# A change to a kernel

A Trainium2 kernel in raw Bass. Each change is traced through the code before it is run; then its result is given, and at the end why.

## The reference

~~~python
import numpy as np
import jax
import jax.numpy as jnp
def _softmax(x, axis=-1):
    return jax.nn.softmax(x, axis=axis)
def _gelu(x):
    return jax.nn.gelu(x, approximate=True)
def _silu(x):
    return jax.nn.silu(x)
def _sigmoid(x):
    return jax.nn.sigmoid(x)
def _layernorm(x, axis=-1, eps=1e-05):
    m = jnp.mean(x, axis=axis, keepdims=True)
    v = jnp.var(x, axis=axis, keepdims=True)
    return (x - m) / jnp.sqrt(v + eps)
def _scatter_add(tgt, idx, src, axis=0):
    return tgt.at[idx].add(src)
def _segment_sum(src, seg, n):
    return jax.ops.segment_sum(src, seg, n)
kernel_name = 'mk_gnn_resnorm_d2_gnn_r16_cf1a6d'
def setup_inputs(seed: int=0):
    np.random.seed(seed)
    _w = jnp.asarray
    def _rec_inputs():
        import jax
        import jax.numpy as jnp
        _gk = jax.random.key(seed)
        x = -0.000202 + 1 * jax.random.normal(jax.random.fold_in(_gk, 1), (6250, 128), jnp.float32)
        src = jax.random.randint(jax.random.fold_in(_gk, 2), (200000,), 0, 6250, jnp.int32)
        dst = jax.random.randint(jax.random.fold_in(_gk, 3), (200000,), 0, 6250, jnp.int32)
        _o = jnp.argsort(dst, stable=True)
        src = src[_o]
        dst = dst[_o]
        edge_type_8 = jax.random.randint(jax.random.fold_in(_gk, 13), (200000,), 0, 8, jnp.int32)
        node_type_4 = jax.random.randint(jax.random.fold_in(_gk, 14), (6250,), 0, 4, jnp.int32)
        return (x, src, dst, edge_type_8, node_type_4)
    x, src, dst, edge_type_8, node_type_4 = _rec_inputs()
    def _L0_gnn_setup():
        import jax, jax.numpy as jnp
        import numpy as np
        N_NODES = 3125
        N_EDGES = 37500
        D = 128
        key = jax.random.key(seed)
        k1, k2, k3, k4, k5 = jax.random.split(key, 5)
        x = jax.random.normal(k1, (N_NODES, D), dtype=jnp.float32)
        W = jax.random.normal(k2, (D, 2 * D), dtype=jnp.float32) * (1.0 / np.sqrt(2 * D))
        b = jax.random.normal(k3, (D,), dtype=jnp.float32) * 0.01
        src = jax.random.randint(k4, (N_EDGES,), 0, N_NODES, dtype=jnp.int32)
        dst = jax.random.randint(k5, (N_EDGES,), 0, N_NODES, dtype=jnp.int32)
        return {'x': x, 'W': W, 'b': b, 'src': src, 'dst': dst}
    _L0_gnn_all = _L0_gnn_setup()
    _L0_gnn_in = {k: v for k, v in _L0_gnn_all.items() if k in ('W', 'b')}
    del _L0_gnn_all
    def _L1_gnn_setup():
        import jax, jax.numpy as jnp
        import numpy as np
        import math
        HIDDEN = 128
        N_NODES = 3125
        N_EDGES = 50000
        N_NTYPES = 4
        N_ETYPES = 8
        def _type_matmul(h, W, types):
            out = jnp.zeros_like(h)
            for t in range(W.shape[0]):
                out = out + jnp.where((types == t)[:, None], h @ W[t], 0.0)
            return out
        def _sparse_softmax(scores, indices, n_segments):
            seg_max = jnp.maximum(jax.ops.segment_max(scores, indices, num_segments=n_segments), -1000000000.0)
            exp_s = jnp.exp(scores - seg_max[indices])
            seg_sum = jax.ops.segment_sum(exp_s, indices, num_segments=n_segments)
            return exp_s / (seg_sum[indices] + 1e-10)
        key = jax.random.key(seed)
        ks = jax.random.split(key, 10)
        x = jax.random.normal(ks[0], (N_NODES, HIDDEN), dtype=jnp.float32)
        edge_index = jax.random.randint(ks[1], (2, N_EDGES), 0, N_NODES, dtype=jnp.int64 if jax.config.read('jax_enable_x64') else jnp.int32)
        edge_type = jax.random.randint(ks[2], (N_EDGES,), 0, N_ETYPES, dtype=jnp.int32)
        node_type = jax.random.randint(ks[3], (N_NODES,), 0, N_NTYPES, dtype=jnp.int32)
        W_Q = jax.random.normal(ks[4], (N_NTYPES, HIDDEN, HIDDEN), dtype=jnp.float32) * 0.02
        W_K = jax.random.normal(ks[5], (N_NTYPES, HIDDEN, HIDDEN), dtype=jnp.float32) * 0.02
        W_V = jax.random.normal(ks[6], (N_NTYPES, HIDDEN, HIDDEN), dtype=jnp.float32) * 0.02
        W_edge = jax.random.normal(ks[7], (N_ETYPES, HIDDEN, HIDDEN), dtype=jnp.float32) * 0.02
        mu = jnp.ones((N_ETYPES,), dtype=jnp.float32)
        return {'x': x, 'edge_index': edge_index, 'edge_type': edge_type, 'node_type': node_type, 'W_Q': W_Q, 'W_K': W_K, 'W_V': W_V, 'W_edge': W_edge, 'mu': mu}
    _L1_gnn_all = _L1_gnn_setup()
    _L1_gnn_in = {k: v for k, v in _L1_gnn_all.items() if k in ('W_Q', 'W_K', 'W_V', 'W_edge', 'mu')}
    del _L1_gnn_all
    return {'x': x, 'src': src, 'dst': dst, 'edge_type_8': edge_type_8, 'node_type_4': node_type_4, 'L0_gnn_W': _L0_gnn_in['W'], 'L0_gnn_b': _L0_gnn_in['b'], 'L1_gnn_W_Q': _L1_gnn_in['W_Q'], 'L1_gnn_W_K': _L1_gnn_in['W_K'], 'L1_gnn_W_V': _L1_gnn_in['W_V'], 'L1_gnn_W_edge': _L1_gnn_in['W_edge'], 'L1_gnn_mu': _L1_gnn_in['mu']}
def reference(x, src, dst, edge_type_8, node_type_4, L0_gnn_W, L0_gnn_b, L1_gnn_W_Q, L1_gnn_W_K, L1_gnn_W_V, L1_gnn_W_edge, L1_gnn_mu):
    import jax
    import jax.numpy as jnp
    def _L0_gnn_ref(x, W, b, src, dst):
        import jax, jax.numpy as jnp
        import numpy as np
        N_NODES = 3125
        N_EDGES = 37500
        D = 128
        N = x.shape[0]
        neigh_sum = jax.ops.segment_sum(x[src], dst, num_segments=N)
        deg = jax.ops.segment_sum(jnp.ones_like(src, dtype=x.dtype), dst, num_segments=N)
        mean = neigh_sum / jnp.maximum(deg, 1.0)[:, None]
        neigh_agg = jnp.where(deg[:, None] > 0, mean, x)
        h = jnp.concatenate([x, neigh_agg], axis=-1)
        return jax.nn.relu(h @ W.T + b)
    def _L1_gnn_ref(x, edge_index, edge_type, node_type, W_Q, W_K, W_V, W_edge, mu):
        import jax, jax.numpy as jnp
        import numpy as np
        import math
        HIDDEN = 128
        N_NODES = 3125
        N_EDGES = 50000
        N_NTYPES = 4
        N_ETYPES = 8
        def _type_matmul(h, W, types):
            out = jnp.zeros_like(h)
            for t in range(W.shape[0]):
                out = out + jnp.where((types == t)[:, None], h @ W[t], 0.0)
            return out
        def _sparse_softmax(scores, indices, n_segments):
            seg_max = jnp.maximum(jax.ops.segment_max(scores, indices, num_segments=n_segments), -1000000000.0)
            exp_s = jnp.exp(scores - seg_max[indices])
            seg_sum = jax.ops.segment_sum(exp_s, indices, num_segments=n_segments)
            return exp_s / (seg_sum[indices] + 1e-10)
        N, d = x.shape
        scale = math.sqrt(d)
        src, dst = (edge_index[0], edge_index[1])
        Q = _type_matmul(x, W_Q, node_type)
        K = _type_matmul(x, W_K, node_type)
        V = _type_matmul(x, W_V, node_type)
        q_dst = Q[dst]
        k_src = K[src]
        k_t = _type_matmul(k_src, W_edge, edge_type)
        scores = jnp.sum(q_dst * k_t, axis=-1) / scale
        scores = scores * mu[edge_type]
        attn = _sparse_softmax(scores, dst, N)
        weighted_v = V[src] * attn[:, None]
        out = jax.ops.segment_sum(weighted_v, dst, num_segments=N)
        return out
    edge_index = jnp.stack([src, dst])
    x = _layernorm(x + _L0_gnn_ref(x, L0_gnn_W, L0_gnn_b, src, dst), axis=-1)
    x = _layernorm(x + _L1_gnn_ref(x, edge_index, edge_type_8, node_type_4, L1_gnn_W_Q, L1_gnn_W_K, L1_gnn_W_V, L1_gnn_W_edge, L1_gnn_mu), axis=-1)
    return x
_drawn_inputs = setup_inputs
def setup_inputs(seed=0):
    import zlib
    import numpy as np
    out = dict(_drawn_inputs(seed))
    spreads = {'L1_gnn_mu': (1.0, 0.6)}
    factors = {'L0_gnn_b': 8.0, 'L1_gnn_W_Q': 8.0, 'L1_gnn_W_K': 8.0, 'L1_gnn_W_edge': 8.0}
    for name, (base, spread) in spreads.items():
        noise = np.random.default_rng([zlib.crc32(name.encode()), seed]).standard_normal(out[name].shape)
        drawn = base * np.exp(spread * noise) if base else spread * noise
        out[name] = jnp.asarray(drawn.astype(out[name].dtype))
    for name, factor in factors.items():
        out[name] = (out[name] * factor).astype(out[name].dtype)
    return out
~~~

## The kernel

This version passes the check below. Parts that the changes do not touch are left out, as marked.

~~~python
from collections import namedtuple
from contextlib import ExitStack
import concourse.bass as bass
from concourse import mybir
ALU = mybir.AluOpType
ACT = mybir.ActivationFunctionType
AX = mybir.AxisListType.X
F32 = mybir.dt.float32
BF16 = mybir.dt.bfloat16
I32 = mybir.dt.int32
U32 = mybir.dt.uint32
P = 128
RUN = 8
COLS = 2 * RUN
# ... lines 15 to 17 left out
NW = 7
GCOLS = 18
HALF = 7
PERIOD = 2 * HALF + GCOLS
HOT_RING = 9
# ... lines 23 to 25 left out
FAR_PLACE = 2.0 ** 14
NONE = 1.0e9
# ... lines 28 to 34 stand in the diff
    NT = wq.shape[0]
    ET = we.shape[0]
    assert D == P and NT * D == 512 and ET * D == 1024
    TILES = -(-N // P)
    LAST = N - (TILES - 1) * P
# ... lines 40 to 46 left out
    CBLKS = -(-NCOLS // P)
    CFULL = E // P
    CTAIL = E - CFULL * P
    NAT = CBLKS * P
    NGR = NAT // PERIOD
    SLOTS = GCOLS * NW
# ... lines 53 to 58 left out
    ND = TILES
    RUNS = 3
# ... lines 61 to 70 left out
    with ExitStack() as ctx:
        def sb(name, shape, dt=F32):
            return ctx.enter_context(nc.sbuf_tensor(name, shape, dt))
        def sem(name):
            return ctx.enter_context(nc.semaphore(name))
        table = nc.dram_tensor("kv_table", (NPAD * ET, 2 * D), F32, kind="Internal").ap()
        table_rows = table.rearrange("(n e) c -> n (e c)", e=ET)
# ... lines 78 to 93 left out
        work = sb("work", [P, 2 * NAT + 2 * NT * D])
        ring = sb("ring", [P, 4 * COLS * 2 * D])
        stage = sb("stage", [P, 2], U32)
        identf = sb("identf", [P, P])
# ... lines 98 to 140 left out
        deg = sb("deg", [P, 2])
# ... lines 142 to 159 left out
        by_type = lambda t: t.rearrange("p (t d) -> p t d", d=D)
        ring_part = parts(ring, [0], 4 * COLS * 2 * D)
        wq_s, wk_s, wv_s = (by_type(ring_part(NT * D)) for _ in range(3))
        we_s = by_type(ring_part(ET * D))
        w0T = by_type(ring_part(2 * D))
        w0_s = ring_part(2 * D)
        x_tile = [ring_part(D) for _ in range(2)]
        acc_flat = ring_part((TILES + 1) * (D + 1))
        acc = acc_flat.rearrange("p (t c) -> p t c", c=D + 1)
        x_nat = acc_flat[:, 0:TILES * D].rearrange("p (t d) -> p t d", d=D)
        kv_rows = ring_part(ET * 2 * D).rearrange("p (e c) -> p e c", c=2 * D)
        tail_flat = ring_part(6 * D)
# ... lines 172 to 180 stand in the diff
        check_b = work[:, NAT:2 * NAT]
        nat_part = parts(picks, [0], TILES * P)
        lo_nat, key_nat, ids_nat = (nat_part(NAT) for _ in range(3))
        lo_i, key_i = lo_nat.bitcast(I32), key_nat.bitcast(I32)
# ... lines 185 to 188 left out
        hot_low = sums_part(HOT_RING * P // 2).bitcast(BF16).rearrange("p (r n) -> p r n", n=P)
        slot_rows = [sums_part(D + 1) for _ in range(2)]
# ... lines 191 to 197 stand in the diff
        kv_ring = [t.rearrange("p (j c) -> p j c", c=2 * D) for t in slot_flat]
        prob = later_part(COLS * P).rearrange("p (j w) -> p j w", w=P)
# ... lines 200 to 214 left out
        bank = [quads[i // 4][:, i % 4, :] for i in range(8)]
        far_scores = quads[1][:, 1:3, 0:P]
# ... lines 217 to 224 stand in the diff
        pads_ready = sem("pads_ready")
# ... lines 226 to 258 left out
        xT_ps = sem("xT_ps")
        xT_copied = sem("xT_copied")
        mean_ready = sem("mean_ready")
# ... lines 262 to 271 left out
        q_ps = sem("q_ps")
# ... lines 273 to 277 left out
        high_ps = sem("high_ps")
# ... lines 279 to 284 stand in the diff
        runs_ps = sem("runs_ps")
        runs_vec = sem("runs_vec")
# ... lines 287 to 348 left out
        def general_start(e):
            e.wait_ge(general_ready, 1)
            return general(e, 0, NAT), general(e, 1, GEN_PAIRS)
        def far_sweep(e, begin, body, end):
            e.wait_ge(general_ready, 1)
            tiles, runs = general(e, 2, FAR_TILES), general(e, 5, FAR_RUNS)
            with e.Fori(0, tiles) as i:
                begin(i)
                with e.Fori(0, runs) as c:
                    body(i * FAR_RUNS + c, c)
                end(i)
        CONSTS = 13
        key_j = check_a.bitcast(I32)[:, 0:KEY_W]
        PAIRS = [-(-(TILES - v) // 2) for v in range(2)]
        FILLS0 = -(-NBLK // SLOTS1)
        TABLES = 13
        KEY_BANK = (4, 5, 6, 4)
        PROB_BANK = (5, 6, 4, 5)
# ... lines 367 to 386 stand in the diff
        def load_columns(e, tile, dram, s):
# ... lines 388 to 399 left out
        def _(sp):
# ... lines 401 to 439 left out
            def load_x(t, k, rows=P):
                sp.dma_start(x_tile[k][0:rows, :], x[bass.ds(t * P, rows), :]).then_inc(x_loaded[k], 16)
                sp.dma_start(ntype_rows[k][:, 0:rows], ntype[bass.ds(t * P, rows)].rearrange("(a n) -> a n", a=1).broadcast_to([P, rows])
                             ).then_inc(types_loaded[k], 16)
            def store(tile):
                sp.wait_ge(x1_ready, tile.t + 1)
                sp.dma_start(x1_dram[bass.ds(tile.t * P + EDGE, P), :], x1_tile[tile.k]).then_inc(x1_stored[tile.k], 16)
# ... lines 447 to 454 stand in the diff
            for t in range(TILES):
# ... lines 456 to 468 stand in the diff
            sp.sem_inc(far_stored, 16)
            def begin(i):
                gate(sp, far_tiles_done, i + 1)
                at = i * FAR_TILE + EDGE
                sp.dma_start(far_q, q_dram[:, bass.ds(at, P)]).then_inc(far_loaded, 16)
                sp.dma_start(far_x1, x1_dram[bass.ds(at, P), :]).then_inc(far_loaded, 16)
            def end(i):
                gate(sp, far_y_ready, i + 1)
                sp.dma_start(y_dram[bass.ds(y_base + i * FAR_TILE, FAR_TILE), :], far_y[0:FAR_TILE, :]).then_inc(far_stored, 16)
            def load_moves(b, k, s):
                sp.dma_start(moves[k][1:4, :], digit_dram[:, bass.ds(b * BLOCK, BLOCK)]).then_inc(s, 16)
# ... lines 480 to 520 left out
        def _(pool):
# ... lines 522 to 527 left out
            pool.iota(part_i[:, :], pattern=[[0, 1]], base=0, channel_multiplier=1).then_inc(consts_ready, 1)
            pool.iota(small_i[:, :], pattern=[[1, 2 * P]], base=0, channel_multiplier=0).then_inc(consts_ready, 1)
            pool.iota(tile_i[:, :], pattern=[[1, NGR]], base=0, channel_multiplier=0).then_inc(consts_ready, 1)
            pool.memset(identf[:, :], 0.0).then_inc(pool_step, 1)
            pool.wait_ge(pool_step, 1)
            pool.affine_select(out=identf[:, :], in_=identf[:, :], compare_op=ALU.not_equal, fill=1.0, base=0,
                               pattern=[[-1, P]], channel_multiplier=1).then_inc(consts_ready, 1)
            pool.memset(onesf[:, :], 1.0).then_inc(consts_ready, 1)
            pool.memset(eps_col[:, :], LN_EPS).then_inc(consts_ready, 1)
            pool.memset(zeros[:, :], 0.0).then_inc(consts_ready, 1)
            pool.memset(x_parts[:, :, D:D + 1], 1.0).then_inc(consts_ready, 1)
            pool.memset(x_parts[:, :, TW - 1:TW], 0.0).then_inc(consts_ready, 1)
            pool.iota(key_j[:, :], pattern=[[1, KEY_W]], base=-MID, channel_multiplier=0).then_inc(consts_ready, 1)
            pool.memset(gen_rows[:, D:D + 1], 1.0).then_inc(consts_ready, 1)
            pool.iota(int_t[:, 1, 0:SLOTS], pattern=[[1, GCOLS], [0, NW]], base=2 * HALF, channel_multiplier=0).then_inc(consts_ready, 1)
            pool.dma_start(mu_b[:, :], mu.rearrange("(a d) -> a d", a=1).broadcast_to([P, ET])).then_inc(L["small"], 16)
            for c in range(TILES // 7):
                ts = slice(7 * c, 7 * c + 7)
                for r, at in enumerate((0, D + 1)):
# ... lines 547 to 551 left out
            with pool.Fori(0, cols) as c:
                gate(pool, gen_done, c + 1)
                pool.tensor_copy(stage[:, 0:1].bitcast(I32), src_n[:, bass.ds(c, 1)]).then_inc(gen_staged, 1)
# ... lines 555 to 604 left out
        def _(pe):
# ... lines 606 to 627 left out
            def slot_sum(i, h):
                if h == 0:
                    pe.wait_ge(picked_ready, i * GCOLS + (GCOLS + 2))
                    pe.wait_ge(slots_vec, i * 3 + 3)
                mm = pe.matmul(bank[2 + i % 2][0:SLOTS, 0:3 * D + 1], picked[:, i % 2, h, 0:SLOTS], x_parts[:, h, 0:3 * D + 1],
                               start=(h == 0), stop=(h == TILES - 1))
                if h == TILES - 1:
                    mm.then_inc(slots_ps, 1)
# ... lines 636 to 645 stand in the diff
                k = 2 * i + h
                pe.wait_ge(run_rows[k % RUNS], (k // RUNS + 1) * (16 * HALF))
                pe.wait_ge(belongs_ready, k + 1)
                if h == 0 and i == 0:
                    gate(pe, gen_done, cols + 1)
                elif h == 0:
                    pe.wait_ge(runs_vec, 3 * i)
                for j in range(HALF):
                    mm = pe.matmul(bank[4][:, 0:3 * D + 1], belongs[h][:, j, :], near[k % RUNS][:, j, 0:3 * D + 1],
# ... lines 655 to 668 stand in the diff
                pe.transpose(front(tile)[:, P:2 * P], mean_s, identf[:, :]).then_inc(meanT_ps, 1)
            def first_product(tile):
                pe.wait_ge(meanT_copied, tile.t + 1)
                if tile.t == 0:
                    pe.wait_ge(w0_ready, 1)
                at = front(tile)[:, 2 * P:3 * P]
                pe.matmul(at, xT, w0T[:, 0, :], start=True, stop=False)
                pe.matmul(at, meanT, w0T[:, 1, :], start=False, stop=True).then_inc(h_ps, 1)
            def transpose_typed(tile):
                pe.wait_ge(x1_ready, tile.t + 1)
                pe.wait_ge(kw_low, tile.t + 1)
                pe.transpose(bank[6][:, 0:P], x1_tile[tile.k], identf[:, :]).then_inc(x1T_ps, 1)
            def project_keys(tile, sums):
                pe.wait_ge(acc_added, sums)
                pe.wait_ge(typedT_ready, tile.t + 1)
                pe.wait_ge(kw_high, tile.t + 1)
                for t in range(NT):
                    mm = pe.matmul(bank[7][:, 0:P], wk_s[:, t, :], x1_typedT[:, t, :], start=(t == 0), stop=(t == NT - 1))
                mm.then_inc(k_ps, 1)
            def project_values(tile):
                for t in range(NT):
                    pe.matmul(bank[5][:, 0:P], x1_typedT[:, t, :], wv_s[:, t, :], start=(t == 0), stop=(t == NT - 1))
            def project_queries(tile):
                for t in range(NT):
                    mm = pe.matmul(bank[5][:, P:2 * P], wq_s[:, t, :], x1_typedT[:, t, :], start=(t == 0), stop=(t == NT - 1))
                mm.then_inc(q_ps, 1)
            def low_keys(tile):
                pe.wait_ge(weights_ready, ET)
                pe.wait_ge(kT_ready, tile.t + 1)
                pe.matmul(bank[6], kT, we_s[:, 0:4, :], start=True, stop=True).then_inc(low_ps, 1)
            def high_keys(tile):
                pe.matmul(bank[7], kT, we_s[:, 4:8, :], start=True, stop=True).then_inc(high_ps, 1)
            PICK_AT = [-(-c * TILES // GCOLS) for c in range(GCOLS)]
            RUN_AT = (2, 23)
            def l0(i, late, early):
                for h in range(TILES):
# ... lines 705 to 710 left out
                    if late:
# ... lines 712 to 721 left out
                        if h == 30:
                            high_keys(late)
                    if h == RUN_AT[1]:
                        run_sum(i, 1)
                    if early:
                        if h == 30:
                            transpose_x(early)
                        if h == 36:
                            transpose_mean(early)
# ... lines 731 to 752 stand in the diff
            pe.wait_ge(L["w0"], 16)
            for k in range(2):
                tr = pe.transpose(bank[6][:, k * P:(k + 1) * P], w0_s[:, k * D:(k + 1) * D], identf[:, :])
# ... lines 756 to 758 left out
            with pe.Fori(0, cols) as c:
                gate(pe, gen_loaded, c * 16 + 16)
                with pe.Fori(0, pairs) as t:
                    gate(pe, gen_hot_ready, c * GEN_PAIRS + t + 1)
                    for o in range(2):
                        mm = pe.matmul(bank[4][:, o * (D + 1):(o + 1) * (D + 1)], gen_hot[:, o * P:(o + 1) * P],
                                       gen_rows[:, :], start=True, stop=True)
# ... lines 766 to 777 stand in the diff
            for b in range(CBLKS):
                tr = pe.transpose(bank[b // 4][:, b % 4 * P:b % 4 * P + P], key_f[:, b * P:(b + 1) * P], identf[:, :])
# ... lines 780 to 787 left out
            def score(k):
                for g in range(4):
                    pe.wait_ge(keysT_ready, k.b * 4 + g + 1)
                    mm = pe.matmul(bank[g], queries[:, :], keysT[:, g, :], start=False, stop=True, skip_group_check=True)
# ... lines 792 to 869 left out
        def _(act):
# ... lines 871 to 903 left out
            def copy_x(tile):
                act.wait_ge(xT_ps, tile.t + 1)
                act.activation(xT, front(tile)[:, 0:P], ACT.Copy).then_inc(xT_copied, 1)
            def copy_mean(tile):
                act.wait_ge(meanT_ps, tile.t + 1)
                act.activation(meanT, front(tile)[:, P:2 * P], ACT.Copy).then_inc(meanT_copied, 1)
            def deviation(tile):
                act.wait_ge(var_ready, tile.t + 1)
                act.activation(rstd[:, :], aggr[:, 1:2], ACT.Sqrt, bias=eps_col[:, 0:1]).then_inc(std_ready, 1)
            def copy_key(tile):
                act.wait_ge(k_ps, tile.t + 1)
# ... lines 915 to 929 stand in the diff
                        if c == 0:
                            act.wait_ge(slots_ps, i + 2)
                        take(i + 1, c, (i + 1) % 2)
                    if late and c == 5:
# ... lines 934 to 939 stand in the diff
                        copy_x(early)
                    if early and c == 13:
# ... lines 942 to 969 stand in the diff
                act.activation(key_idx[:, at].bitcast(I32), bank[q][:, 0:at.stop - at.start], ACT.Copy).then_inc(keys_ready, 1)
# ... lines 971 to 976 left out
            def copy_keys(k):
                for g in range(4):
                    act.wait_ge(keysT_ps, k.b * 4 + g + 1)
                    act.activation(keysT[:, g, :], bank[KEY_BANK[g]], ACT.Copy).then_inc(keysT_ready, 1)
# ... lines 981 to 996 left out
            for n in range(-1, NBLK + 1):
                old, new, older = blk(n), blk(n + 1), blk(n - 1)
# ... lines 999 to 1006 left out
        def _(dve):
# ... lines 1008 to 1115 left out
            def hot(n, par, q):
                dve.wait_ge(pick_ps, n * GCOLS + (q * BATCH + BATCH))
                for c in range(q * BATCH, (q + 1) * BATCH):
                    dve.tensor_scalar(hot_low[:, c % HOT_RING, :], iota_n[:, :], keys_g[:, par, 1, c:c + 1], None, ALU.is_equal)
                    ins = dve.tensor_scalar(hot_key[:, c % HOT_RING, :], iota_k[:, :], keys_g[:, par, 0, c:c + 1], None,
                                            ALU.is_equal)
                ins.then_inc(hot_ready, 1)
            def join_parts(n, par):
                y, rows = bank[2 + par], slot_rows[par]
                dve.wait_ge(slots_ps, n + 3)
                dve.tensor_copy(rows[0:SLOTS, :], y[0:SLOTS, 0:D + 1]).then_inc(slots_vec, 1)
                for p in range(1, 3):
                    dve.wait_ge(slots_vec, n * 3 + (p + 6))
                    dve.tensor_tensor(rows[0:SLOTS, 0:D], rows[0:SLOTS, 0:D], y[0:SLOTS, p * D + 1:(p + 1) * D + 1], ALU.add
                                      ).then_inc(slots_vec, 1)
            def place_slots(i):
                dve.tensor_scalar(slot_hot[i % 2][0:SLOTS, :], iota_s[0:SLOTS, :], slot_node[0:SLOTS, i:i + 1], None, ALU.is_equal)
            def add_nodes(i):
# ... lines 1134 to 1140 stand in the diff
                if k >= 2:
                    dve.wait_ge(runs_ps, k - 1)
                first = gathered_cols(i) + h * HALF
                dve.tensor_tensor(belongs[h], col_keys[:, 1, first:first + HALF].unsqueeze(2).broadcast_to([P, HALF, P]),
                                  iota_g[:, :].unsqueeze(1).broadcast_to([P, HALF, P]), ALU.is_equal).then_inc(belongs_ready, 1)
            def add_runs(i):
                y = bank[4]
                dve.wait_ge(runs_ps, 2 * i + 2)
                dve.wait_ge(acc_added, added(i))
                dve.tensor_copy(run_sums[:, :], y[:, 0:D + 1]).then_inc(runs_vec, 1)
                for p in range(1, 3):
                    dve.wait_ge(runs_vec, 3 * i + p)
                    dve.tensor_tensor(run_sums[:, 0:D], run_sums[:, 0:D], y[:, p * D + 1:(p + 1) * D + 1], ALU.add
                                      ).then_inc(runs_vec, 1)
                dve.wait_ge(runs_vec, 3 * i + 3)
                for t, ps in ((i, slice(0, P - EDGE)), (i - 1, slice(P - EDGE, P)))[0:2 if i else 1]:
                    dve.tensor_tensor(acc[ps, t, :], acc[ps, t, :], run_sums[ps, :], ALU.add).then_inc(acc_added, 1)
            TV = 7
            def tile_link(tile, ins, k):
                ins.then_inc(tile_vec, 1)
                dve.wait_ge(tile_vec, tile.t * TV + k)
            def mean(tile, added):
                dve.wait_ge(acc_added, added)
                node = acc[:, tile.t, :]
                dve.tensor_scalar(deg[:, 1:2], node[:, D:D + 1], 0.0, None, ALU.is_equal)
# ... lines 1166 to 1179 stand in the diff
            def normalise_x1(tile):
                dve.wait_ge(std_ready, tile.t + 1)
                tile_link(tile, dve.reciprocal(rstd[:, :], rstd[:, :]), 7)
                dve.wait_ge(x1_stored[tile.k], (tile.turn + 1) * 16)
                dve.tensor_scalar(x1_tile[tile.k], rows_f, aggr[:, 0:1], rstd[:, 0:1], ALU.subtract, ALU.mult
# ... lines 1185 to 1202 stand in the diff
                if k == 0:
                    ins = dve.tensor_scalar(spare_n[:, :], dst_n[:, :], 3, 15, ALU.arith_shift_right, ALU.bitwise_and)
                elif k == 1:
                    ins = dve.tensor_scalar(X, spare_n[:, :], -2.0, 16.0, ALU.mult, ALU.add)
                elif k == 2:
                    ins = dve.tensor_scalar(spare_n[:, :], dst_n[:, :], 7, None, ALU.bitwise_and)
                elif k == 3:
                    ins = dve.tensor_scalar(Y, spare_n[:, :], -2.0, 8.0, ALU.mult, ALU.add)
                elif k == 4:
                    ins = dve.scalar_tensor_tensor(Z, X, 0.25, X, ALU.mult, ALU.mult)
                elif k == 5:
                    ins = dve.scalar_tensor_tensor(spare_b, Y, 0.25, Y, ALU.mult, ALU.mult)
                elif k == 7:
                    ins = dve.tensor_scalar(spare_b, dst_n[:, :], 0.0, FAR_PLACE, ALU.is_lt, ALU.mult)
                else:
                    ins = dve.tensor_tensor(Z, Z, spare_b, ALU.add)
# ... lines 1219 to 1259 left out
            with dve.Fori(0, cols) as c:
                dve.tensor_scalar(gen_dst[:, :], dst_n[:, bass.ds(c, 1)], away[:, 1:2], None, ALU.add).then_inc(gen_vec, 1)
                gate(dve, gen_vec, c * (GEN_PAIRS + 1) + 1)
                with dve.Fori(0, pairs) as t:
# ... lines 1264 to 1266 left out
                    two = acc[:, bass.ds(t * 2, 2), :]
                    dve.tensor_tensor(two, two, bank[4][:, 0:2 * (D + 1)].rearrange("p (t c) -> p t c", c=D + 1), ALU.add
                                      ).then_inc(gen_added, 1)
                    gate(dve, gen_added, c * GEN_PAIRS + t + 1)
                    dve.tensor_scalar(gen_dst[:, :], gen_dst[:, :], -2.0 * P, None, ALU.add).then_inc(gen_vec, 1)
# ... lines 1272 to 1291 stand in the diff
                return dve.memset(state, 0.0)
# ... lines 1293 to 1297 left out
            dve.tensor_scalar(far_neg[:, :], identf[:, :], NEG, None, ALU.mult)
# ... lines 1299 to 1310 left out
            dve.sem_inc(prob_copied, 8)
# ... lines 1312 to 1318 stand in the diff
                dve.wait_ge(largest_ready, k.b + 1)
# ... lines 1320 to 1322 left out
            def next_floor(k, reset):
                dve.wait_ge(max_ready, k.b + 1)
                dve.tensor_tensor(floor2[:, 1 - k.par, :], negmax[:, k.par:k.par + 1].broadcast_to([P, 2]),
# ... lines 1326 to 1422 left out
def kernel(**inputs):
# ... lines 1424 to 1429 left out
    for name in _INS:
        a = _np.ascontiguousarray(inputs[name])
        arrays[f"in_{name}_dram"] = a
        args.append(nc.dram_tensor(f"in_{name}_dram", a.shape, _mybir.dt.from_np(a.dtype), kind="ExternalInput").ap())
    args.append(nc.dram_tensor("out_0_dram", inputs["x"].shape, _mybir.dt.float32, kind="ExternalOutput").ap())
# ... lines 1435 to 1437 left out
~~~

## The check

Each version is built for the chip and then run in the instruction-level simulator with its race detector on. The run must end, and the outputs must be finite and agree with the reference within bounds. A version can fail by a data race, a semaphore race, a deadlock, NaN or inf, wrong values, a read of memory that it has not written, or a refusal by the build. The simulator fills memory that was never written with NaN and refuses most reads of bytes that still belong to an earlier tile.

## Change 1, to the kernel above

~~~diff
--- before.py
+++ after.py
@@ -28,7 +28,7 @@
 LN_EPS = 1e-5
 SUM_EPS = 1e-10
 Block = namedtuple("Block", "b par u fill")
-Tile = namedtuple("Tile", "t k turn")
+Tile = namedtuple("Tile", "t k turn x fill")
 def gnn_kernel(nc, x, src, dst, etype, ntype, w0, b0, wq, wk, wv, we, mu, out):
     N, D = x.shape
     E = src.shape[0]
@@ -172,9 +172,11 @@
         x1_tile = [tail_flat[:, k * D:(k + 1) * D] for k in range(2)]
         xT, meanT, kT, mean_s = (tail_flat[:, k * D:(k + 1) * D] for k in range(2, 6))
         rows_f = ring_part(D)
+        x_tile.append(ring_part(D))
         near_flat = ring_part(2 * HALF * TW // 2)
         near = [near_flat[:, 0:HALF * TW // 2], near_flat[:, HALF * TW // 2:], src_n[:, 0:HALF * TW // 2].bitcast(F32)]
         near = [t.bitcast(BF16).rearrange("p (j c) -> p j c", c=TW) for t in near]
+        kv_other = near_flat[:, 0:ET * 2 * D].rearrange("p (e c) -> p e c", c=2 * D)
         belongs = [t.bitcast(BF16).rearrange("p (j n) -> p j n", n=P) for t in (ring_part(HALF * P // 2), more_belongs[:, :])]
         check_a = near_flat[:, 0:NAT]
         check_f = work[:, 0:NAT]
@@ -191,7 +193,7 @@
         slot_hot = [sums_part(2 * P) for _ in range(2)]
         col_keys = work[:, 0:2 * NAT].rearrange("p (a c) -> p a c", c=NAT)
         col_ids = col_keys[:, 0, :].bitcast(U32)
-        ntype_rows = [work[:, 2 * NAT + k * P:2 * NAT + (k + 1) * P].bitcast(I32) for k in range(2)]
+        ntype_rows = [work[:, 2 * NAT + k * P:2 * NAT + (k + 1) * P].bitcast(I32) for k in range(3)]
         x1_typedT = by_type(work[:, 2 * NAT + NT * D:2 * NAT + 2 * NT * D])
         later_part = parts(sums, [0], SUMS)
         slot_flat = [ring[:, u * COLS * 2 * D:(u + 1) * COLS * 2 * D] for u in range(SLOTS1)]
@@ -217,8 +219,8 @@
         scores = quads[0][:, :, :].rearrange("p a b -> p (a b)")
         L = {n: sem("loaded_" + n) for n in ("src", "dst", "etype", "w0", "weights", "small")}
         x_part_loaded = [sem(f"x_part{c}") for c in range(TILES // 7)]
-        x_loaded = [sem(f"x_loaded{k}") for k in range(2)]
-        types_loaded = [sem(f"types_loaded{k}") for k in range(2)]
+        x_loaded = [sem(f"x_loaded{k}") for k in range(3)]
+        types_loaded = [sem(f"types_loaded{k}") for k in range(3)]
         gates_passed = sem("gates_passed")
         consts_ready = sem("consts_ready")
         pool_step = sem("pool_step")
@@ -279,6 +281,7 @@
         kw_low = sem("kw_low")
         kw_high = sem("kw_high")
         row_stored = sem("row_stored")
+        other_stored = sem("other_stored")
         parts_stored = sem("parts_stored")
         run_rows = [sem(f"run_rows{u}") for u in range(RUNS)]
         belongs_ready = sem("belongs_ready")
@@ -367,20 +370,24 @@
         DIGIT_OPS = 9
         DIGIT_STEP = 4
         def tile(t):
-            return Tile(t, t % 2, t // 2)
+            return Tile(t, t % 2, t // 2, t % 2 if t < TILES - 1 else 2, t // 2 if t < TILES - 1 else 0)
+        def kv_of(tile):
+            return kv_other if tile.t == TILES - 2 else kv_rows
         def gathered_cols(i):
             return i * PERIOD
         def dense_cols(i):
             return i * PERIOD + 2 * HALF
         def by_period(t):
             return t.rearrange("p (k r) -> p k r", r=PERIOD)
-        FRONT_BANK = {TILES - 1: 0, TILES - 2: 4}
+        FRONT_BANK = {TILES - 1: 4, TILES - 2: 1, TILES - 3: 0}
         def front(tile):
             return bank[FRONT_BANK[tile.t] if tile.t in FRONT_BANK else 5]
+        def nodes_bank(i):
+            return bank[2 + (ND - 2) % 2 if i == ND - 1 else 7]
         def added(i):
             return 3 * i if i else 1
         def sweep(body):
-            for i in range(ND):
+            for i in range(ND - 1):
                 body(i, tile(i - 3) if i >= 3 else None, tile(i - 2) if i >= 2 else None)
         def blk(b):
             return Block(b, b % 2, b % SLOTS1, b // SLOTS1) if 0 <= b < NBLK else None
@@ -447,8 +454,8 @@
                 sp.wait_ge(kw_low, tile.t + 2)
                 sp.wait_ge(kw_high, tile.t + 2)
                 sp.wait_ge(v_spread, tile.t + 2)
-                sp.dma_start(table_rows[bass.ds(tile.t * P, P), :], kv_rows.rearrange("p e c -> p (e c)")
-                             ).then_inc(row_stored, 16)
+                sp.dma_start(table_rows[bass.ds(tile.t * P, P), :], kv_of(tile).rearrange("p e c -> p (e c)")
+                             ).then_inc(other_stored if tile.t == TILES - 2 else row_stored, 16)
                 sp.wait_ge(q_copied, tile.t + 2)
                 sp.dma_start(q_dram[:, bass.ds(tile.t * P + EDGE, P)], q_tile[:, tile.k, :]).then_inc(q_stored[tile.k], 16)
             load_x(0, 0)
@@ -456,13 +463,16 @@
                 if t == 12:
                     sp.wait_ge(digit_vec, DIGIT_OPS)
                     store_digits()
-                if t + 1 < TILES:
-                    load_x(t + 1, (t + 1) % 2, P if t + 2 < TILES else LAST)
+                if t == TILES - 6:
+                    load_x(TILES - 1, 2, LAST)
+                if t + 2 < TILES:
+                    load_x(t + 1, (t + 1) % 2)
                 store(tile(t))
             for k in range(2):
                 sp.wait_ge(x1_stored[k], 16 * PAIRS[k] + 16)
                 sp.wait_ge(q_stored[k], 16 * PAIRS[k] + 16)
-            sp.wait_ge(row_stored, 16 * TILES)
+            sp.wait_ge(row_stored, 16 * (TILES - 1))
+            sp.wait_ge(other_stored, 16)
             sp.wait_ge(pads_stored, 64)
             sp.wait_ge(digits_stored, 96)
             sp.sem_inc(l1_start, 1)
@@ -636,10 +646,10 @@
             def node_sum(i):
                 pe.wait_ge(slots_vec, i * 3 + 9)
                 pe.wait_ge(acc_added, added(i) if i > 0 else 1)
-                if i >= 3:
+                if 3 <= i < ND - 1:
                     pe.wait_ge(kw_high, i - 1)
                 for o in range(2):
-                    mm = pe.matmul(bank[7][:, o * (D + 1):(o + 1) * (D + 1)], slot_hot[i % 2][0:SLOTS, o * P:(o + 1) * P],
+                    mm = pe.matmul(nodes_bank(i)[:, o * (D + 1):(o + 1) * (D + 1)], slot_hot[i % 2][0:SLOTS, o * P:(o + 1) * P],
                                    slot_rows[i % 2][0:SLOTS, :], start=True, stop=True)
                 mm.then_inc(nodes_ps, 1)
             def run_sum(i, h):
@@ -655,14 +665,14 @@
                                    start=(h == 0 and j == 0), stop=(h == 1 and j == HALF - 1))
                 mm.then_inc(runs_ps, 1)
             def transpose_x(tile):
-                pe.wait_ge(x_loaded[tile.k], (tile.turn + 1) * 16)
+                pe.wait_ge(x_loaded[tile.x], (tile.fill + 1) * 16)
                 if tile.t == TILES - 1:
+                    pe.wait_ge(runs_vec, 3 * ND)
+                elif tile.t >= TILES - 3:
                     pe.wait_ge(picked_ready, ND * GCOLS + 2)
-                elif tile.t == TILES - 2:
-                    pe.wait_ge(runs_vec, 3 * ND)
                 else:
                     pe.wait_ge(q_copied, tile.t + 1)
-                pe.transpose(front(tile)[:, 0:P], x_tile[tile.k], identf[:, :]).then_inc(xT_ps, 1)
+                pe.transpose(front(tile)[:, 0:P], x_tile[tile.x], identf[:, :]).then_inc(xT_ps, 1)
             def transpose_mean(tile):
                 pe.wait_ge(xT_copied, tile.t + 1)
                 pe.wait_ge(mean_ready, tile.t + 1)
@@ -731,22 +741,42 @@
                         if h == 42:
                             first_product(early)
                     slot_sum(i, h)
-            def finish_and_begin(old, new):
-                transpose_typed(old)
-                transpose_mean(new)
-                project_keys(old, added(ND))
-                project_values(old)
-                first_product(new)
-                project_queries(old)
-                low_keys(old)
-                high_keys(old)
-            def late_part(tile):
-                transpose_typed(tile)
-                project_keys(tile, added(ND))
-                project_values(tile)
-                project_queries(tile)
-                low_keys(tile)
-                high_keys(tile)
+            def l0_last(late, early, second):
+                i = ND - 1
+                for h in range(TILES):
+                    if h == RUN_AT[0]:
+                        run_sum(i, 0)
+                    if h == 6:
+                        node_sum(i - 1)
+                    if h == 9:
+                        transpose_typed(late)
+                    if h == 12:
+                        transpose_x(early)
+                    if h == 16:
+                        project_keys(late, added(i))
+                    if h == 18:
+                        project_values(late)
+                    if h == 20:
+                        transpose_mean(early)
+                    if h == 21:
+                        project_queries(late)
+                    if h == RUN_AT[1]:
+                        run_sum(i, 1)
+                    if h == 25:
+                        first_product(early)
+                    if h == 27:
+                        low_keys(late)
+                    if h == 30:
+                        high_keys(late)
+                    if h == 33:
+                        transpose_x(second)
+                    if h == 42:
+                        transpose_mean(second)
+                    if h == 45:
+                        transpose_typed(early)
+                    if h == 47:
+                        first_product(second)
+                    slot_sum(i, h)
             tables()
             cols, pairs = general_start(pe)
             pe.wait_ge(tab_copied, TABLES)
@@ -766,12 +796,29 @@
                     mm.then_inc(gen_ps, 1)
             pe.wait_ge(x_low, 2 * (TILES // 7))
             sweep(l0)
-            transpose_x(tile(TILES - 2))
+            third, second, last = (tile(TILES - n) for n in (3, 2, 1))
+            l0_last(tile(TILES - 4), third, second)
+            project_keys(third, added(ND) - 1)
             node_sum(ND - 1)
-            finish_and_begin(tile(TILES - 3), tile(TILES - 2))
-            transpose_x(tile(TILES - 1))
-            finish_and_begin(tile(TILES - 2), tile(TILES - 1))
-            late_part(tile(TILES - 1))
+            transpose_x(last)
+            project_values(third)
+            project_queries(third)
+            low_keys(third)
+            transpose_mean(last)
+            high_keys(third)
+            first_product(last)
+            transpose_typed(second)
+            project_keys(second, added(ND))
+            project_values(second)
+            project_queries(second)
+            low_keys(second)
+            high_keys(second)
+            transpose_typed(last)
+            project_keys(last, added(ND))
+            project_values(last)
+            low_keys(last)
+            high_keys(last)
+            project_queries(last)
             pe.wait_ge(keys_nat, 1)
             pe.wait_ge(picked_ready, ND * GCOLS + 2)
             pe.wait_ge(slots_vec, ND * 3 + 6)
@@ -915,15 +962,19 @@
                 act.activation(kT, bank[7][:, 0:P], ACT.Copy).then_inc(kT_ready, 1)
             def copy_projected(tile):
                 act.wait_ge(q_ps, tile.t + 1)
-                if tile.t > 0:
-                    act.wait_ge(row_stored, tile.t * 16)
-                act.activation(kv_rows[:, :, D:2 * D], bank[5][:, 0:P].unsqueeze(1).broadcast_to([P, ET, D]), ACT.Copy
+                if tile.t == TILES - 2:
+                    act.wait_ge(runs_ps, 2 * ND)
+                elif tile.t > 0:
+                    act.wait_ge(row_stored, min(tile.t, TILES - 2) * 16)
+                act.activation(kv_of(tile)[:, :, D:2 * D], bank[5][:, 0:P].unsqueeze(1).broadcast_to([P, ET, D]), ACT.Copy
                                ).then_inc(v_spread, 1)
+            def copy_queries(tile):
+                act.wait_ge(q_ps, tile.t + 1)
                 act.wait_ge(q_stored[tile.k], (tile.turn + 1) * 16)
                 act.activation(q_tile[:, tile.k, :], bank[5][:, P:2 * P], ACT.Copy).then_inc(q_copied, 1)
             def copy_high(tile):
                 act.wait_ge(high_ps, tile.t + 1)
-                act.activation(kv_rows[:, 4:8, 0:D], by_type(bank[7]), ACT.Copy).then_inc(kw_high, 1)
+                act.activation(kv_of(tile)[:, 4:8, 0:D], by_type(bank[7]), ACT.Copy).then_inc(kw_high, 1)
             def l0(i, late, early):
                 for c in range(GCOLS):
                     if i + 1 < ND:
@@ -934,6 +985,7 @@
                         copy_key(late)
                     if late and c == 7:
                         copy_projected(late)
+                        copy_queries(late)
                     if late and c == 11:
                         copy_high(late)
                     if early and c == 11:
@@ -942,28 +994,39 @@
                         copy_mean(early)
                     if early and c == 16:
                         deviation(early)
-            def late_part(tile):
-                copy_key(tile)
-                copy_projected(tile)
-                copy_high(tile)
             act.sem_inc(v_spread, 1)
-            def finish_and_begin(old, new):
-                copy_mean(new)
-                copy_key(old)
-                copy_projected(old)
-                deviation(new)
-                copy_high(old)
             tables()
             act.wait_ge(w0_ps, 1)
             act.activation(w0T[:, :, :], by_type(bank[6][:, 0:2 * P]), ACT.Copy).then_inc(w0_ready, 1)
             for c in range(GCOLS):
                 take(0, c, 0)
             sweep(l0)
-            copy_x(tile(TILES - 2))
-            finish_and_begin(tile(TILES - 3), tile(TILES - 2))
-            copy_x(tile(TILES - 1))
-            finish_and_begin(tile(TILES - 2), tile(TILES - 1))
-            late_part(tile(TILES - 1))
+            fourth, third, second, last = (tile(TILES - n) for n in (4, 3, 2, 1))
+            copy_x(third)
+            copy_key(fourth)
+            copy_mean(third)
+            copy_projected(fourth)
+            copy_queries(fourth)
+            deviation(third)
+            copy_high(fourth)
+            copy_x(second)
+            copy_mean(second)
+            deviation(second)
+            copy_key(third)
+            copy_x(last)
+            copy_projected(third)
+            copy_queries(third)
+            copy_mean(last)
+            copy_high(third)
+            deviation(last)
+            copy_key(second)
+            copy_projected(second)
+            copy_queries(second)
+            copy_high(second)
+            copy_key(last)
+            copy_projected(last)
+            copy_high(last)
+            copy_queries(last)
             for q in range(4):
                 act.wait_ge(keys_ps, q + 1)
                 at = slice(q * 512, min(NAT, (q + 1) * 512))
@@ -1134,7 +1197,7 @@
                 dve.wait_ge(nodes_ps, i + 1)
                 dve.wait_ge(acc_added, 3 * i + 2)
                 two = acc[:, i:i + 2, :]
-                dve.tensor_tensor(two, two, bank[7][:, 0:2 * (D + 1)].rearrange("p (t c) -> p t c", c=D + 1), ALU.add
+                dve.tensor_tensor(two, two, nodes_bank(i)[:, 0:2 * (D + 1)].rearrange("p (t c) -> p t c", c=D + 1), ALU.add
                                   ).then_inc(acc_added, 1)
             def belong(i, h):
                 k = 2 * i + h
@@ -1166,14 +1229,14 @@
                 tile_link(tile, dve.tensor_scalar(deg[:, 0:1], node[:, D:D + 1], 1.0, None, ALU.max), 1)
                 tile_link(tile, dve.reciprocal(deg[:, 0:1], deg[:, 0:1]), 2)
                 tile_link(tile, dve.tensor_scalar(mean_s, node[:, 0:D], deg[:, 0:1], None, ALU.mult), 3)
-                dve.wait_ge(x_loaded[tile.k], (tile.turn + 1) * 16)
-                dve.scalar_tensor_tensor(mean_s, x_tile[tile.k], deg[:, 1:2], mean_s, ALU.mult, ALU.add).then_inc(mean_ready, 1)
+                dve.wait_ge(x_loaded[tile.x], (tile.fill + 1) * 16)
+                dve.scalar_tensor_tensor(mean_s, x_tile[tile.x], deg[:, 1:2], mean_s, ALU.mult, ALU.add).then_inc(mean_ready, 1)
             def relu(tile):
                 dve.wait_ge(h_ps, tile.t + 1)
                 if tile.t == 0:
                     dve.wait_ge(L["weights"], 80)
                 tile_link(tile, dve.tensor_tensor(rows_f, front(tile)[:, 2 * P:3 * P], bias_b[:, :], ALU.add), 4)
-                tile_link(tile, dve.scalar_tensor_tensor(rows_f, rows_f, 0.0, x_tile[tile.k], ALU.max, ALU.add), 5)
+                tile_link(tile, dve.scalar_tensor_tensor(rows_f, rows_f, 0.0, x_tile[tile.x], ALU.max, ALU.add), 5)
                 dve.bn_stats(stats[:, :], rows_f).then_inc(tile_vec, 1)
                 dve.wait_ge(tile_vec, tile.t * TV + 6)
                 dve.bn_aggr(aggr[:, :], stats[:, :]).then_inc(var_ready, 1)
@@ -1185,18 +1248,18 @@
                                   ).then_inc(x1_ready, 1)
             def by_types(tile):
                 dve.wait_ge(x1T_ps, tile.t + 1)
-                dve.wait_ge(types_loaded[tile.k], (tile.turn + 1) * 16)
+                dve.wait_ge(types_loaded[tile.x], (tile.fill + 1) * 16)
                 if tile.t > 0:
                     dve.wait_ge(q_ps, tile.t)
                 for t in range(NT):
-                    ins = dve.scalar_tensor_tensor(x1_typedT[:, t, :], ntype_rows[tile.k], float(t), bank[6][:, 0:P],
+                    ins = dve.scalar_tensor_tensor(x1_typedT[:, t, :], ntype_rows[tile.x], float(t), bank[6][:, 0:P],
                                                    ALU.is_equal, ALU.mult)
                 ins.then_inc(typedT_ready, 1)
             def copy_low(tile):
                 dve.wait_ge(low_ps, tile.t + 1)
-                if tile.t > 0:
-                    dve.wait_ge(row_stored, tile.t * 16)
-                dve.tensor_copy(kv_rows[:, 0:4, 0:D], by_type(bank[6])).then_inc(kw_low, 1)
+                if 0 < tile.t != TILES - 2:
+                    dve.wait_ge(row_stored, min(tile.t, TILES - 2) * 16)
+                dve.tensor_copy(kv_of(tile)[:, 0:4, 0:D], by_type(bank[6])).then_inc(kw_low, 1)
             def digit_op(k):
                 dve.wait_ge(*((digit_vec, k) if k else (keys_nat, 1)))
                 X, Y, Z = (digits[:, i, :] for i in range(3))
@@ -1272,20 +1335,30 @@
                     gate(dve, gen_vec, c * (GEN_PAIRS + 1) + t + 2)
                 dve.sem_inc(gen_done, 1)
             sweep(l0)
+            fourth, third, second, last = (tile(TILES - n) for n in (4, 3, 2, 1))
+            join_parts(ND - 2, (ND - 2) % 2)
+            add_nodes(ND - 2)
+            by_types(fourth)
+            mean(third, added(ND - 1))
+            add_runs(ND - 1)
+            place_slots(ND - 1)
+            relu(third)
+            copy_low(fourth)
+            normalise_x1(third)
+            mean(second, added(ND) - 1)
+            relu(second)
+            by_types(third)
+            normalise_x1(second)
             join_parts(ND - 1, (ND - 1) % 2)
-            before, last = tile(TILES - 2), tile(TILES - 1)
-            mean(before, added(ND) - 1)
             add_nodes(ND - 1)
-            by_types(tile(TILES - 3))
-            relu(before)
-            copy_low(tile(TILES - 3))
-            normalise_x1(before)
             mean(last, added(ND))
-            by_types(before)
+            copy_low(third)
             relu(last)
-            copy_low(before)
+            by_types(second)
             normalise_x1(last)
+            copy_low(second)
             by_types(last)
+            copy_low(last)
             def fresh():
                 dve.memset(floor2[:, 0, 0:1], NONE)
                 dve.memset(floor2[:, 0, 1:2], 2 * NONE)
@@ -1312,7 +1385,6 @@
             dve.sem_inc(state_ready, 1)
             dve.sem_inc(floor_ready, 1)
             dve.sem_inc(l1_init, 1)
-            copy_low(last)
             def maximum(k):
                 dve.wait_ge(score_ps, k.b + 1)
                 dve.reduce_max(largest[:, :], scores, AX).then_inc(largest_ready, 1)
~~~

### Trace

1. Hunks in order.
   - `Tile` gains `x` and `fill`.
   - A third `x_tile` comes from `ring_part(D)`, ahead of `near_flat`. `kv_other` aliases `near_flat`.
   - `ntype_rows`, `x_loaded` and `types_loaded` go from 2 to 3. `other_stored` is new.
   - `tile`, `kv_of`, `FRONT_BANK` and `nodes_bank` change, and `sweep` is one trip shorter.
   - SP: the table store picks its buffer, the last load moves to t == TILES - 6, and the final waits change.
   - PE: `node_sum`, `transpose_x`, a new `l0_last`, and a new tail.
   - ACT: `copy_projected` is split, and a new tail is written out.
   - DVE: reads through `tile.x`, `copy_low`, a new tail, and `copy_low(last)` moves earlier.

2. Sizes. N = 6250, so TILES = ND = 49 and LAST = 6250 - 48*128 = 106. Tile 48 is (k 0, turn 24, x 2, fill 0) and tile 47 is (k 1, turn 23, x 1, fill 23). With TW about 386, the printed ring parts add to about 16000 of 16384 floats. `kv_other` needs 2048 of the 2702 in `near_flat`. Both fit as far as the printed parts go.

3. Does `kv_other` overwrite gathered rows still in use? Only tile 47 writes it. ACT waits `runs_ps, 2 * ND` = 98, which follows the last run sum. DVE's `copy_low(second)` comes after `add_runs(ND - 1)`, which waits the same 98. The hazard closes there. The store goes to `other_stored`, and SP waits 16 on it before `l1_start`.

4. `row_stored` counts. Tiles 0..46 and 48 add 48*16, which matches `16 * (TILES - 1)`. Tile 46 waits 46*16. Tile 48 waits min(48, 47)*16 = 752, so the stores of tiles 0..46 have landed before `kv_rows` is overwritten.

5. PSUM banks.
   - Tile 46 uses bank 0 and tile 47 bank 1, after `picked_ready` 49*18+2 = 884. The pick banks' own lines are left out.
   - Tile 48 uses bank 4 after `runs_vec` 147, so `add_runs(48)` has read it.
   - `nodes_bank(48)` is bank 3. `slot_sum(47)` filled it and `join_parts(47)` drained it (`slots_vec` 150), while `node_sum(48)` waits 153.
   - `project_keys(second, added(ND))` waits 147, so `add_nodes(48)` has read bank 3 before the key transposes reach it.
   - Bank 5 for tile 46: `project_keys` waits `kw_high` 47, which `copy_high(45)` raises after both copies out of bank 5. The Trainium skill states that ScalarE's queue is strict FIFO, so this orders them.

6. Is there a cycle in the tail? For PE h=33, `transpose_x(47)` needs `load_x(47)`, which SP issues after `store(45)`. That store needs `copy_low(45)`, `copy_high(45)` and `copy_queries(45)`. Their products come at h=21, 27 and 30, and DVE's `relu(46)` ahead of `copy_low(45)` needs h=25. All lie earlier on PE. `transpose_mean(47)` at h=42 needs `mean(47)`, which follows `normalise_x1(46)`. For tile 48, ACT's `copy_projected(last)` waits `q_ps` 49, the last PE product, and the PE instructions before it need only `copy_key(48)`. No cycle appears.

7. Accumulation. `mean(third, 144)` has nodes 45 and 46 and runs 46 and 47. `mean(second, 146)` has nodes 46 and 47 and runs 47 and 48. `mean(last, 147)` has everything. `tile_vec` keeps seven per tile in the order 46, 47, 48. Calls to `belong` for i = 48 sit in lines left out, and nothing printed shows them lost.

8. Buffer reuse. `mean_s` is rewritten only after `relu` of the tile before, which waited `h_ps`. `xT` is rewritten after `xT_ps`, behind the previous `first_product` on PE. `x1_tile` is rewritten after `by_types` of the tile two back and after `x1_stored`. These close.

9. Who writes the third `x_tile`? The only printed writer is `load_x(TILES - 1, 2, LAST)`, with `x_tile[k][0:rows, :]` and rows = 106. Partitions 106..127 get nothing from it. Before the change the last tile was loaded into slot 0, where tile 46 had already filled all 128 partitions, so the remainder was stale but finite. Now slot 2 is filled exactly once (fill 0). The same holds for `ntype_rows[2][:, 0:rows]`: columns 106..127 of it are not loaded.

10. Does anything else write those partitions first? The slot is cut from `ring` between `rows_f` and `near_flat`. `check_a`, `key_j` and the gathers in `near[0]` and `near[1]` follow `near_flat`, which now starts after it. `acc_flat`, `kv_rows` and `tail_flat` end before it. `kv_ring` is written only in the second layer. The printed pool memsets name `identf`, `onesf`, `eps_col`, `zeros`, `x_parts` and `gen_rows`. Some setup lines are left out, but the diff adds no fill, and no printed line fills the slot.

11. Is the short part read? `pe.transpose(front(tile)[:, 0:P], x_tile[tile.x], identf[:, :])` takes all 128 partitions. The Trainium skill describes the PE transpose as a matmul of the data against an identity. `mean` also reads all of `x_tile[tile.x]` in `scalar_tensor_tensor`, and `relu` adds it into `rows_f`. These rows feed `x1_tile[0]`, its transpose, the typed matmuls, and the `kv_table` and x1 stores. Nothing masks partitions 106..127 on this path.

12. Forecast. Ordering, semaphore counts and banks look sound. The fault met first is the 22 unfilled partitions of the new slot, read on every schedule when tile 48 begins. They carry the simulator's NaN fill into transposes, sums and stores. It should surface as NaN on the way, with a report of an unwritten read as the near alternative. Only a fill in an unprinted line would save it.

Verdict before the run: it produces NaN or inf (chance of passing: 24 in 100).

### Result

The version produced NaN or inf.

~~~text
NonfiniteError: banks1 has 2816 nan elements, 17.1875%
~~~

## Trying a fix

Steps 9 to 12 found it. `banks1` fits `quads[1]`, which holds bank 4, tile 48's `front`. Its transpose turns the 22 unfilled partitions of `x_tile[2]` into 22 columns on 128 partitions: 22 * 128 = 2816, or 17.1875% of 128 * 128. `ntype_rows[2]` has the same gap.

~~~diff
--- before.py
+++ after.py
@@ -371,5 +371,5 @@
         DIGIT_STEP = 4
         def tile(t):
-            return Tile(t, t % 2, t // 2, t % 2 if t < TILES - 1 else 2, t // 2 if t < TILES - 1 else 0)
+            return Tile(t, t % 2, t // 2, t % 2 if t < TILES - 1 else 2, t // 2 if t < TILES - 1 else int(LAST < P))
         def kv_of(tile):
             return kv_other if tile.t == TILES - 2 else kv_rows
@@ -449,4 +449,8 @@
                 sp.dma_start(ntype_rows[k][:, 0:rows], ntype[bass.ds(t * P, rows)].rearrange("(a n) -> a n", a=1).broadcast_to([P, rows])
                              ).then_inc(types_loaded[k], 16)
+                if rows < P:
+                    sp.dma_start(x_tile[k][rows:P, :], x[bass.ds(0, P - rows), :]).then_inc(x_loaded[k], 16)
+                    sp.dma_start(ntype_rows[k][:, rows:P], ntype[bass.ds(0, P - rows)].rearrange("(a n) -> a n", a=1).broadcast_to([P, P - rows])
+                                 ).then_inc(types_loaded[k], 16)
             def store(tile):
                 sp.wait_ge(x1_ready, tile.t + 1)
~~~

Real rows 0 to 21 and their types fill the rest of both third slots. The destinations are disjoint from the first loads. With `fill` 1 every printed reader waits 32, the full sum of two DMAs, so neither can be missed. Padding nodes keep finite values, as before the change. The new risks are a left-out wait on these counts and a later fault in the rewritten tail that the NaN hid; the printed tail orders look sound. Chance of passing: 77 in 100.

The patched version passed the check.

The run confirms that filling both third slots ends the NaN; the patched version was not run on a chip. The patch cures the fault and keeps all of the change, at the price of two more small DMAs. The forecast's "every printed reader waits 32" is too wide: `relu` reads `x_tile[tile.x]` with no such wait of its own and follows `mean` on DVE. No run tested the `ntype_rows` hunk alone.

## Why change 1 failed

The deciding rule, NaN fill of unwritten memory, comes from the check's text. Before the change the last tile's short load went into slot 0, which full tiles such as tile 46 had already filled, so its remaining partitions and type columns were stale but finite.

On a chip those bytes are whatever was left there. In the printed products they stay in padding nodes, but later readers of those rows are left out, so harm is unclear (not run).

The trace in hindsight. Step 9 decided it, with step 11 for the full 128-partition read; both hold. Step 10 rested partly on left-out setup lines, as did step 5 for the pick banks and step 7 for the `belong` calls. The first result settles that no unprinted line filled the slot, and that NaN in the bank was reported rather than an unwritten read. Step 12 expected spread into sums and stores; the message stops at the bank. Step 6 is wrong that the PE instructions before `q_ps` 49 need only `copy_key(48)`: `transpose_typed(last)` also waits `x1_ready` 49 and `kw_low` 49, and `project_keys(last, added(ND))` waits `typedT_ready` 49 and `kw_high` 49. None of these needs `copy_projected(last)`, so its finding of no cycle stands. The patched version's pass also clears, for that run, the order and count doubts of steps 3 to 8.

To carry over. When a partial last tile moves from a reused buffer to a fresh one, check who writes the rows or columns beyond its short load before any read that covers them.
